# Number of row staging buffers in the gate stage, and the store semaphores that go with them

A Trainium2 kernel in raw Bass, reviewed for correctness before it was run.

## The reference

~~~python
import numpy as np
import jax
import jax.numpy as jnp
def _softmax(x, axis=-1):
    return jax.nn.softmax(x, axis=axis)
def _gelu(x):
    return jax.nn.gelu(x, approximate=True)
def _silu(x):
    return jax.nn.silu(x)
def _sigmoid(x):
    return jax.nn.sigmoid(x)
def _layernorm(x, axis=-1, eps=1e-05):
    m = jnp.mean(x, axis=axis, keepdims=True)
    v = jnp.var(x, axis=axis, keepdims=True)
    return (x - m) / jnp.sqrt(v + eps)
def _scatter_add(tgt, idx, src, axis=0):
    return tgt.at[idx].add(src)
def _segment_sum(src, seg, n):
    return jax.ops.segment_sum(src, seg, n)
kernel_name = 'mk_seq_postln_d2_jaxref_r4_eaa70e'
def setup_inputs(seed: int=0):
    np.random.seed(seed)
    _w = jnp.asarray
    def _L0_attn_setup():
        import jax, jax.numpy as jnp
        import numpy as np
        HEAD_NUM = 16
        key = jax.random.key(seed)
        ks = jax.random.split(key, 9)
        B, S, D = (4, 512, 256)
        def xavier(k, shape):
            limit = jnp.sqrt(6.0 / (shape[0] + shape[1]))
            return jax.random.uniform(k, shape, jnp.float32, -limit, limit)
        return {'x': jax.random.normal(ks[0], (B, S, D), jnp.float32), 'Wq': xavier(ks[1], (D, D)), 'bq': jnp.zeros((D,), jnp.float32), 'Wk': xavier(ks[2], (D, D)), 'bk': jnp.zeros((D,), jnp.float32), 'Wv': xavier(ks[3], (D, D)), 'bv': jnp.zeros((D,), jnp.float32), 'Wo': xavier(ks[4], (D, D)), 'bo': jnp.zeros((D,), jnp.float32)}
    _L0_attn_in = _L0_attn_setup()
    def _L0_ffn_setup():
        import jax, jax.numpy as jnp
        import numpy as np
        D_MODEL = 256
        N_EXPERTS = 8
        TOP_K = 2
        FFN_HIDDEN = 4 * D_MODEL
        key = jax.random.key(seed)
        ks = jax.random.split(key, 6)
        def xavier(k, shape):
            fan_in, fan_out = (shape[-2], shape[-1])
            lim = jnp.sqrt(6.0 / (fan_in + fan_out))
            return jax.random.uniform(k, shape, jnp.float32, -lim, lim)
        x = jax.random.normal(ks[0], (4, 512, D_MODEL), jnp.float32)
        w_gate = xavier(ks[1], (N_EXPERTS, D_MODEL))
        W1 = xavier(ks[2], (N_EXPERTS, D_MODEL, FFN_HIDDEN))
        b1 = jnp.zeros((N_EXPERTS, FFN_HIDDEN), jnp.float32)
        W2 = xavier(ks[3], (N_EXPERTS, FFN_HIDDEN, D_MODEL))
        b2 = jnp.zeros((N_EXPERTS, D_MODEL), jnp.float32)
        return {'x': x, 'w_gate': w_gate, 'W1': W1, 'b1': b1, 'W2': W2, 'b2': b2}
    _L0_ffn_in = _L0_ffn_setup()
    def _L1_attn_setup():
        import jax, jax.numpy as jnp
        import numpy as np
        from jax import lax
        NUM_LEVELS = 2
        NUM_HEADS = 16
        LN_EPS = 1e-05
        ATTN_EPS = 1e-06
        def dwconv(x, filt):
            C = x.shape[-1]
            return lax.conv_general_dilated(x, filt[:, None, :], window_strides=(1,), padding='SAME', dimension_numbers=('NWC', 'WIO', 'NWC'), feature_group_count=C)
        def linear_attention(x, num_heads):
            B, N, C = x.shape
            d = C // num_heads
            h = x.reshape(B, N, num_heads, d)
            q = jax.nn.elu(h) + 1.0
            k = q
            v = h
            kv = jnp.einsum('bnhd,bnhe->bhde', k, v)
            z = k.sum(axis=1)
            num = jnp.einsum('bnhd,bhde->bnhe', q, kv)
            den = jnp.einsum('bnhd,bhd->bnh', q, z)[..., None] + ATTN_EPS
            return (num / den).reshape(B, N, C)
        def layer_norm(x, gamma, beta):
            mu = jnp.mean(x, axis=-1, keepdims=True)
            var = jnp.mean(jnp.square(x - mu), axis=-1, keepdims=True)
            return (x - mu) * lax.rsqrt(var + LN_EPS) * gamma + beta
        key = jax.random.key(seed)
        ks = jax.random.split(key, 7)
        B, S, C, K = (8, 1024, 256, 4)
        x = jax.random.normal(ks[0], (B, S, C), dtype=jnp.float32)
        scale = 1.0 / np.sqrt(K)
        h_filter = jax.random.normal(ks[1], (K, C), dtype=jnp.float32) * scale
        g_filter = jax.random.normal(ks[2], (K, C), dtype=jnp.float32) * scale
        h_synth = jax.random.normal(ks[3], (K, C), dtype=jnp.float32) * scale
        g_synth = jax.random.normal(ks[4], (K, C), dtype=jnp.float32) * scale
        norm_gamma = jnp.ones((C,), dtype=jnp.float32)
        norm_beta = jnp.zeros((C,), dtype=jnp.float32)
        return {'x': x, 'h_filter': h_filter, 'g_filter': g_filter, 'h_synth': h_synth, 'g_synth': g_synth, 'norm_gamma': norm_gamma, 'norm_beta': norm_beta}
    _L1_attn_in = _L1_attn_setup()
    def _L1_ffn_setup():
        import jax, jax.numpy as jnp
        import numpy as np
        CAPACITY_FACTOR = 1.25
        key = jax.random.key(seed)
        ks = jax.random.split(key, 6)
        B, S, H, E = (4, 1024, 256, 8)
        scale = 1.0 / np.sqrt(H)
        return {'tokens': jax.random.normal(ks[0], (B, S, H), dtype=jnp.float32), 'gate_w': jax.random.normal(ks[1], (E, H), dtype=jnp.float32) * scale, 'w1': jax.random.normal(ks[2], (E, H, H), dtype=jnp.float32) * scale, 'b1': jax.random.normal(ks[3], (E, H), dtype=jnp.float32) * 0.01, 'w2': jax.random.normal(ks[4], (E, H, H), dtype=jnp.float32) * scale, 'b2': jax.random.normal(ks[5], (E, H), dtype=jnp.float32) * 0.01}
    _L1_ffn_in = _L1_ffn_setup()
    _d = {'L0_attn_x': _L0_attn_in['x'], 'L0_attn_Wq': _L0_attn_in['Wq'], 'L0_attn_bq': _L0_attn_in['bq'], 'L0_attn_Wk': _L0_attn_in['Wk'], 'L0_attn_bk': _L0_attn_in['bk'], 'L0_attn_Wv': _L0_attn_in['Wv'], 'L0_attn_bv': _L0_attn_in['bv'], 'L0_attn_Wo': _L0_attn_in['Wo'], 'L0_attn_bo': _L0_attn_in['bo'], 'L0_ffn_w_gate': _L0_ffn_in['w_gate'], 'L0_ffn_W1': _L0_ffn_in['W1'], 'L0_ffn_b1': _L0_ffn_in['b1'], 'L0_ffn_W2': _L0_ffn_in['W2'], 'L0_ffn_b2': _L0_ffn_in['b2'], 'L1_attn_h_filter': _L1_attn_in['h_filter'], 'L1_attn_g_filter': _L1_attn_in['g_filter'], 'L1_attn_h_synth': _L1_attn_in['h_synth'], 'L1_attn_g_synth': _L1_attn_in['g_synth'], 'L1_attn_norm_gamma': _L1_attn_in['norm_gamma'], 'L1_attn_norm_beta': _L1_attn_in['norm_beta'], 'L1_ffn_gate_w': _L1_ffn_in['gate_w'], 'L1_ffn_w1': _L1_ffn_in['w1'], 'L1_ffn_b1': _L1_ffn_in['b1'], 'L1_ffn_w2': _L1_ffn_in['w2'], 'L1_ffn_b2': _L1_ffn_in['b2']}
    _x0 = _d['L0_attn_x']
    _d['L0_attn_x'] = jax.random.normal(jax.random.fold_in(jax.random.key(seed), 1), (4, 1024, 256), dtype=_x0.dtype)
    del _x0
    return _d
def reference(L0_attn_x, L0_attn_Wq, L0_attn_bq, L0_attn_Wk, L0_attn_bk, L0_attn_Wv, L0_attn_bv, L0_attn_Wo, L0_attn_bo, L0_ffn_w_gate, L0_ffn_W1, L0_ffn_b1, L0_ffn_W2, L0_ffn_b2, L1_attn_h_filter, L1_attn_g_filter, L1_attn_h_synth, L1_attn_g_synth, L1_attn_norm_gamma, L1_attn_norm_beta, L1_ffn_gate_w, L1_ffn_w1, L1_ffn_b1, L1_ffn_w2, L1_ffn_b2):
    def _L0_attn_ref(x, Wq, bq, Wk, bk, Wv, bv, Wo, bo):
        import jax, jax.numpy as jnp
        import numpy as np
        HEAD_NUM = 16
        B, S, D = x.shape
        H = HEAD_NUM
        hd = D // H
        def proj(W, b):
            return (x @ W.T + b).reshape(B, S, H, hd).transpose(0, 2, 1, 3)
        Q, K, V = (proj(Wq, bq), proj(Wk, bk), proj(Wv, bv))
        scale = 1.0 / jnp.sqrt(jnp.float32(hd))
        scores = jnp.einsum('bhqd,bhkd->bhqk', Q, K) * scale
        attn = jax.nn.softmax(scores, axis=-1)
        out = jnp.einsum('bhqk,bhkd->bhqd', attn, V)
        out = out.transpose(0, 2, 1, 3).reshape(B, S, D)
        return out @ Wo.T + bo
    def _L0_ffn_ref(x, w_gate, W1, b1, W2, b2):
        import jax, jax.numpy as jnp
        import numpy as np
        D_MODEL = 256
        N_EXPERTS = 8
        TOP_K = 2
        FFN_HIDDEN = 4 * D_MODEL
        B, S, D = x.shape
        flat_x = x.reshape(-1, D)
        gate = jax.nn.softmax(flat_x @ w_gate.T, axis=-1)
        topk_scores, topk_idx = jax.lax.top_k(gate, TOP_K)
        cw = (jax.nn.one_hot(topk_idx, N_EXPERTS, dtype=flat_x.dtype) * topk_scores[..., None]).sum(axis=1)
        h = jax.nn.gelu(jnp.einsum('td,edh->teh', flat_x, W1) + b1, approximate=False)
        y = jnp.einsum('teh,ehd->ted', h, W2) + b2
        out = jnp.einsum('ted,te->td', y, cw)
        return out.reshape(B, S, D)
    def _L1_attn_ref(x, h_filter, g_filter, h_synth, g_synth, norm_gamma, norm_beta):
        import jax, jax.numpy as jnp
        import numpy as np
        from jax import lax
        NUM_LEVELS = 2
        NUM_HEADS = 16
        LN_EPS = 1e-05
        ATTN_EPS = 1e-06
        def dwconv(x, filt):
            C = x.shape[-1]
            return lax.conv_general_dilated(x, filt[:, None, :], window_strides=(1,), padding='SAME', dimension_numbers=('NWC', 'WIO', 'NWC'), feature_group_count=C)
        def linear_attention(x, num_heads):
            B, N, C = x.shape
            d = C // num_heads
            h = x.reshape(B, N, num_heads, d)
            q = jax.nn.elu(h) + 1.0
            k = q
            v = h
            kv = jnp.einsum('bnhd,bnhe->bhde', k, v)
            z = k.sum(axis=1)
            num = jnp.einsum('bnhd,bhde->bnhe', q, kv)
            den = jnp.einsum('bnhd,bhd->bnh', q, z)[..., None] + ATTN_EPS
            return (num / den).reshape(B, N, C)
        def layer_norm(x, gamma, beta):
            mu = jnp.mean(x, axis=-1, keepdims=True)
            var = jnp.mean(jnp.square(x - mu), axis=-1, keepdims=True)
            return (x - mu) * lax.rsqrt(var + LN_EPS) * gamma + beta
        low = x
        highs = []
        lens = []
        for _ in range(NUM_LEVELS):
            lens.append(low.shape[1])
            l = dwconv(low, h_filter)[:, ::2]
            h = dwconv(low, g_filter)[:, ::2]
            highs.append(h)
            low = l
        low = linear_attention(low, NUM_HEADS)
        for h, L in zip(reversed(highs), reversed(lens)):
            up_l = jnp.repeat(low, 2, axis=1)[:, :L]
            up_h = jnp.repeat(h, 2, axis=1)[:, :L]
            low = dwconv(up_l, h_synth) + dwconv(up_h, g_synth)
        return layer_norm(x + low, norm_gamma, norm_beta)
    def _L1_ffn_ref(tokens, gate_w, w1, b1, w2, b2):
        import jax, jax.numpy as jnp
        import numpy as np
        CAPACITY_FACTOR = 1.25
        B, S, H = tokens.shape
        E = gate_w.shape[0]
        N = B * S
        cap = int(CAPACITY_FACTOR * N / E)
        x = tokens.reshape(N, H)
        probs = jax.nn.softmax(x @ gate_w.T, axis=-1)
        top2_w, top2_idx = jax.lax.top_k(probs, 2)
        a_e = top2_idx.reshape(-1)
        a_w = top2_w.reshape(-1)
        tok_id = jnp.arange(2 * N) // 2
        counts = jnp.bincount(a_e, length=E)
        keep = counts <= cap
        valid = keep[a_e]
        onehot = jax.nn.one_hot(a_e, E, dtype=jnp.int32)
        pos = jnp.take_along_axis(jnp.cumsum(onehot, axis=0) - 1, a_e[:, None], axis=1)[:, 0]
        p = jnp.where(valid, jnp.minimum(pos, cap - 1), cap)
        x_a = x[tok_id]
        buf = jnp.zeros((E, cap + 1, H), dtype=x.dtype).at[a_e, p].set(x_a)
        h = jax.nn.silu(jnp.einsum('ech,efh->ecf', buf, w1) + b1[:, None, :])
        y = jnp.einsum('ecf,egf->ecg', h, w2) + b2[:, None, :]
        contrib = y[a_e, p] * (a_w * valid.astype(x.dtype))[:, None]
        out = contrib.reshape(N, 2, H).sum(axis=1)
        return out.reshape(B, S, H)
    x = L0_attn_x
    x = _layernorm(x + _L0_attn_ref(x, L0_attn_Wq, L0_attn_bq, L0_attn_Wk, L0_attn_bk, L0_attn_Wv, L0_attn_bv, L0_attn_Wo, L0_attn_bo), axis=-1)
    x = _layernorm(x + _L0_ffn_ref(x, L0_ffn_w_gate, L0_ffn_W1, L0_ffn_b1, L0_ffn_W2, L0_ffn_b2), axis=-1)
    x = _layernorm(x + _L1_attn_ref(x, L1_attn_h_filter, L1_attn_g_filter, L1_attn_h_synth, L1_attn_g_synth, L1_attn_norm_gamma, L1_attn_norm_beta), axis=-1)
    x = _layernorm(x + _L1_ffn_ref(x, L1_ffn_gate_w, L1_ffn_w1, L1_ffn_b1, L1_ffn_w2, L1_ffn_b2), axis=-1)
    return x
_drawn_inputs = setup_inputs
def setup_inputs(seed=0):
    import zlib
    import numpy as np
    out = dict(_drawn_inputs(seed))
    spreads = {'L0_attn_bq': (0.0, 0.465),
     'L0_attn_bk': (0.0, 2.0),
     'L0_attn_bv': (0.0, 0.1),
     'L0_attn_bo': (0.0, 0.1),
     'L0_ffn_b1': (0.0, 0.1),
     'L0_ffn_b2': (0.0, 0.1),
     'L1_attn_norm_gamma': (1.0, 0.2),
     'L1_attn_norm_beta': (0.0, 0.1)}
    factors = {'L1_ffn_b1': 64.0, 'L1_ffn_b2': 48.402}
    for name, (base, spread) in spreads.items():
        noise = np.random.default_rng([zlib.crc32(name.encode()), seed]).standard_normal(out[name].shape)
        drawn = base * np.exp(spread * noise) if base else spread * noise
        out[name] = jnp.asarray(drawn.astype(out[name].dtype))
    for name, factor in factors.items():
        out[name] = (out[name] * factor).astype(out[name].dtype)
    return out
~~~

## The kernel before

This version passed the check below.

Parts that the change does not touch are left out, as marked.

~~~python
from contextlib import ExitStack
import concourse.bass as bass
from concourse import mybir
FP32 = mybir.dt.float32
BF16 = mybir.dt.bfloat16
I32 = mybir.dt.int32
ALU = mybir.AluOpType
ACT = mybir.ActivationFunctionType
AX = mybir.AxisListType
P = 128
B, S, D = 4, 1024, 256
N = B * S
H, HD = 16, 16
KC = D // P
NT = N // P
TB = S // P
E = 8
NH = B * H
L1, L2 = S // 2, S // 4
HALF = 512
SCALE = float(HD) ** -0.5
PARTS = 3
STACK = 6 * HD
RING = 3
MAXROWS = 2
SLOTS = 4
HEADS = 8
BLOCKS = 8
class Mem:
# ... lines 30 to 39 left out
    def sb(self, name, shape, dt=FP32):
        return self.stack.enter_context(self.nc.sbuf_tensor(self.label(name), shape, dt))
    def ps(self, name, shape=(P, HALF), dt=FP32):
        return self.stack.enter_context(self.nc.psum_tensor(self.label(name), list(shape), dt))
    def sem(self, name):
        self.sems.append(self.stack.enter_context(self.nc.semaphore(self.label(name))))
# ... lines 46 to 103 left out
def stage_project(nc, a, c):
    CH = HALF
# ... lines 106 to 232 left out
def stage_attention(nc, a, c):
    KT = TB
    with ExitStack() as stack:
# ... lines 236 to 249 left out
        LOADS, ROWS = 6 * 16, 7 * 16
# ... lines 251 to 257 left out
        ROWS_AT, COPY_AT = 2, 1
        SPARES = -SLOTS * (2 * KT + 1) % RING
        EDGES = (0, 3, 6, KT)
        BURSTS = len(EDGES) - 1
# ... lines 262 to 275 left out
        FIRST_ROWS = 2 * KT + 4
        PROLOGUE = 2 * 2 * KT + 1
# ... lines 278 to 281 left out
        PER_GROUP = SLOTS * (2 * KT + 1) + SPARES
# ... lines 283 to 290 left out
        with nc.Block() as block:
# ... lines 292 to 338 left out
            def _(pool):
# ... lines 340 to 367 left out
                for h in range(2 * B):
                    pool.wait_ge(c.x_loaded[h], 16)
                    nc.gpsimd.tensor_tensor(xin[h][:, :, :], xin[h][:, :, :],
                                            bcast(bo[:, :].unsqueeze(1), [P, TB // 2, D]), ALU.add).then_inc(c.bias_added, 1)
            @block.tensor
            def _(pe):
# ... lines 374 to 413 left out
                                if step != kt or kind not in kinds:
                                    continue
                                at, out = before + j, bank(SLOTS, last, u, j)
                                if kind == "rows":
                                    rows_unit(n + 1, u + 1, at, out)
                                else:
                                    max_unit((u + 2) % SLOTS, kt, int(kind[3]), at, out, taken(SLOTS, last, u, kt, kind))
                        for kt in range(KT):
                            if kt == 0:
                                pe.wait_ge(slot_loaded[u], g * ROWS + ROWS)
                                if ahead:
                                    pe.wait_ge(slot_loaded[(u + 2) % SLOTS], (g + (u >= 2)) * ROWS + LOADS)
                            emit(kt, ("max0",))
                            wait_from(pe, exp_done, n * KT + kt - 1)
                            for half in range(2):
                                mm = nc.tensor.matmul(p_s[kt % 2][:, half * HALF:(half + 1) * HALF],
                                                      ks[:, u, kt * P:(kt + 1) * P],
                                                      qs[:, u, half * HALF:(half + 1) * HALF],
                                                      start=True, stop=True)
                            mm.then_inc(scores_ready, 1)
                            emit(kt, ("rows", "max1"))
                            if kt == 1 and not (first and u == 0):
                                pv(n - 1, u + 1, BURSTS - 1)
                            if kt in (4, 7):
                                pv(n, u, (kt - 4) // 3)
                groups(pe, SLOTS, body)
                pv(NH - 1, SLOTS - 1, BURSTS - 1)
            @block.scalar
            def _(act):
                def copy_o(n, u):
                    act.wait_ge(pv_done, (n + 1) * BURSTS)
                    wait_from(act, c.o_stored[u % 2], (n - u % 2) * 8)
                    nc.scalar.activation(o_sb[:, u % 2, :], p_o[:, 0:2 * P], ACT.Copy).then_inc(o_copied, 1)
                def body(g, first, last):
                    for u in range(SLOTS):
                        n = g * SLOTS + u
                        for kt in range(KT):
                            act.wait_ge(scores_ready, n * KT + kt + 1)
                            if kt in EDGES:
                                wait_from(act, pv_done, (n - 1) * BURSTS + EDGES.index(kt) + 1)
                            nc.scalar.activation(pt[:, kt, :], p_s[kt % 2][:, :], ACT.Exp, scale=SCALE)\
                                .then_inc(exp_done, 1)
                            if kt == COPY_AT and not (first and u == 0):
                                copy_o(n - 1, u + 1)
                groups(act, SLOTS, body)
                copy_o(NH - 1, SLOTS - 1)
            @block.vector
            def _(dve):
                def reduce_unit(n, u, qt, half, at, src, count=1):
                    if half == 0 and qt == 0:
                        wait_from(dve, best_done, n - 1)
                    dve.wait_ge(ring_ready, at + 1)
                    nc.vector.tensor_reduce(unit_max[:, u % 2, half, qt:qt + 1], src[:, :], axis=AX.X,
                                            op=ALU.max).then_inc(ring_used, count)
                def combine(n, u, at):
                    dve.wait_ge(ring_used, at + 1)
                    wait_from(dve, parts_done, n - 1)
                    nc.vector.tensor_tensor(best[u % 2][:, :], unit_max[:, u % 2, 0, :], unit_max[:, u % 2, 1, :],
                                            ALU.max).then_inc(best_done, 1)
                def copy_rows(u, at, src):
                    dve.wait_ge(ring_ready, at + 1)
                    nc.vector.tensor_copy(negt[u % 2][:, :], src[0:MAXROWS * KT, 0:P // 2].bitcast(BF16))\
                        .then_inc(ring_used, 1)
                nc.vector.sem_inc(c.scaled, 1)
                for at, u, qt, half in first_units():
                    if u is None:
                        copy_rows(0, at, ring[at % RING])
                        continue
                    reduce_unit(u, u, qt, half, at, ring[at % RING])
                    if qt == KT - 1 and half == 1:
                        combine(u, u, at)
                def body(g, first, last):
                    for u in range(HEADS):
                        n = g * HEADS + u
                        before = count_before(HEADS, g, last, u)
                        for j, (kt, kind) in enumerate(units(HEADS, last, u)):
                            at, src = before + j, bank(HEADS, last, u, j)
                            if kind == "rows":
                                copy_rows(u + 1, at, src)
                            elif kind == "spare":
                                continue
                            else:
                                reduce_unit(n + 2, u, kt, int(kind[3]), at, src, taken(HEADS, last, u, kt, kind))
                                if kt == KT - 1 and kind == "max1":
                                    combine(n + 2, u, at)
                        if not first and u == 2:
                            dve.wait_ge(c.den_loaded, g * 16)
                            nc.vector.reciprocal(c.rden[:, :], c.den[:, :]).then_inc(c.inverted, 1)
                        if not first and u == 5:
                            dve.wait_ge(c.raw_loaded, g * 16)
                            dve.wait_ge(c.inv_loaded, g * 16)
                            scale_block(nc.vector, c, g - 1)
                groups(dve, HEADS, body)
        mem.clear()
class Chain:
    def __init__(self, eng, sem):
        self.eng, self.sem, self.count = eng, sem, 0
    def __call__(self, instruction):
        instruction.then_inc(self.sem, 1)
        self.count += 1
        self.eng.wait_ge(self.sem, self.count)
def bcast(ap, shape):
    return ap.to_broadcast(shape)
def stage_output(nc, a, c, w2, w2_loaded):
    PAIRS, HB = TB // 2, TB // 2
    with ExitStack() as stack:
        mem = Mem(nc, stack)
        wo, xin = c.wo, c.xin
        p_y = [mem.ps(f"c_ps_y{u}") for u in range(4)]
        made, summed = mem.sem("c_made"), mem.sem("c_summed")
        roots, order = Roots(nc, mem), mem.sem("c_order")
        LAST = (BLOCKS - 1) * 16 + 16
        FC = w2.shape[1] // E
        w2_experts = a.w2_0.rearrange("e (f p) d -> e p f d", p=P)
        with nc.Block() as block:
            @block.sync
            def _(sp):
                for p in range(2):
                    sp.wait_ge(c.o_stored[p], NH // 2 * 16)
                sp.wait_ge(c.scaled, BLOCKS)
                load_block(sp, c, BLOCKS)
                sp.wait_ge(c.inverted, BLOCKS)
                store_reciprocals(sp, c, BLOCKS)
                sp.wait_ge(c.inv_stored, LAST)
                load_reciprocals(sp, c, BLOCKS)
                for e in range(E // 2):
                    sp.dma_start(w2[:, e * FC:(e + 1) * FC, :], w2_experts[e]).then_inc(w2_loaded, 16)
            @block.tensor
            def _(pe):
                pe.wait_ge(c.wo_loaded, 16)
                for i in range(NT // 2):
                    b, s = i // PAIRS, i % PAIRS
                    wait_from(pe, summed, i - 3)
                    pe.wait_ge(c.scaled, min(2 * b + 2, BLOCKS) + 1)
                    for j in range(2):
                        t = 2 * s + j
                        for k in range(KC):
                            mm = nc.tensor.matmul(p_y[i % 4][:, j * D:(j + 1) * D],
                                                  c.o_t[:, 2 * b + k, t * P:(t + 1) * P],
                                                  wo[:, k, :], start=(k == 0), stop=(k == KC - 1))
                    mm.then_inc(made, 1)
            @block.vector
            def _(dve):
                for i in range(NT // 2):
                    b, s = i // PAIRS, i % PAIRS
                    if i == 2:
                        dve.wait_ge(c.den_loaded, LAST)
                        nc.vector.reciprocal(c.rden[:, :], c.den[:, :]).then_inc(c.inverted, 1)
                    if i == 8:
                        dve.wait_ge(c.raw_loaded, LAST)
                        dve.wait_ge(c.inv_loaded, LAST)
                        scale_block(nc.vector, c, BLOCKS - 1)
                    dve.wait_ge(made, i + 1)
                    if s % 2 == 0:
                        dve.wait_ge(c.bias_added, b * 2 + s // 2 + 1)
                    nc.vector.tensor_tensor(
                        c.y[:, 2 * i:2 * i + 2, :].rearrange("p a d -> p (a d)"), p_y[i % 4][:, :],
                        xin[2 * b + s // 2][:, s % 2 * 2:s % 2 * 2 + 2, :].rearrange("p a d -> p (a d)"), ALU.add)\
                        .then_inc(summed, 1)
                    dve.wait_ge(summed, i + 1)
                    for j in range(2):
                        last = row_stats(nc, c, 2 * i + j)
                link = Chain(dve, order)
                link(last)
                roots.vector(dve, c, link)
            @block.scalar
            def _(act):
                roots.scalar(act)
        mem.clear()
class Roots:
    def __init__(self, nc, mem):
        self.nc = nc
        self.var, self.root, self.tmp = [mem.sb("r_" + name, [P, NT]) for name in ("var", "root", "tmp")]
        self.var_ready, self.root_ready = mem.sem("r_var_ready"), mem.sem("r_root_ready")
    def vector(self, dve, c, link):
        v, var, tmp = self.nc.vector, self.var, self.tmp
        even, odd = c.six[:, :, 1], c.six[:, :, 4]
        v.tensor_tensor(var[:, :], c.six[:, :, 2], c.six[:, :, 5], ALU.add)
        v.tensor_tensor(c.mean[:, :], even, odd, ALU.add)
        link(v.tensor_tensor(tmp[:, :], even, odd, ALU.subtract))
        v.tensor_scalar(var[:, :], var[:, :], 1.0 / D, 1e-5, ALU.mult, ALU.add)
        v.tensor_scalar(c.mean[:, :], c.mean[:, :], 0.5, None, ALU.mult)
        link(v.scalar_tensor_tensor(out=tmp[:, :], in0=tmp[:, :], scalar=0.25, in1=tmp[:, :],
                                    op0=ALU.mult, op1=ALU.mult))
        v.tensor_tensor(var[:, :], var[:, :], tmp[:, :], ALU.add).then_inc(self.var_ready, 1)
        dve.wait_ge(self.root_ready, 1)
        link(v.reciprocal(c.rstd[:, :], self.root[:, :]))
        link(v.tensor_tensor(tmp[:, :], c.rstd[:, :], c.rstd[:, :], ALU.mult))
        link(v.tensor_tensor(tmp[:, :], tmp[:, :], var[:, :], ALU.mult))
        link(v.tensor_scalar(tmp[:, :], tmp[:, :], -0.5, 1.5, ALU.mult, ALU.add))
        link(v.tensor_tensor(c.rstd[:, :], c.rstd[:, :], tmp[:, :], ALU.mult))
        link(v.scalar_tensor_tensor(out=c.nmr[:, :], in0=c.mean[:, :], scalar=-1.0, in1=c.rstd[:, :],
                                    op0=ALU.mult, op1=ALU.mult))
    def scalar(self, act):
        act.wait_ge(self.var_ready, 1)
        self.nc.scalar.activation(self.root[:, :], self.var[:, :], ACT.Sqrt).then_inc(self.root_ready, 1)
def normalised(nc, c, out, i):
    return nc.vector.tensor_scalar(out, c.y[:, bass.ds(i, 1), :].rearrange("p a d -> p (a d)"),
                                   c.rstd[:, bass.ds(i, 1)], c.nmr[:, bass.ds(i, 1)], ALU.mult, ALU.add)
def stage_gate(nc, c, wgate, rows):
    HB, HALVES, BUFS, TURNS = TB // 2, 2 * B, 8, 6
    GROUPS, COLS = 4, TB * P // 4
    with ExitStack() as stack:
        mem = Mem(nc, stack)
        wg = mem.sb("g_w", [P, KC, 32])
        st = [mem.sb(f"g_rows{u}", [P, HB, D]) for u in range(BUFS)]
        xt = [mem.sb(f"g_rows_t{u}", [P, KC, TB * P]) for u in range(2)]
        lt = [mem.sb(f"g_logits_t{u}", [P, COLS]) for u in range(2)]
        p_tr = [mem.ps(f"g_ps_t{u}") for u in range(TURNS)]
        p_l, p_g = mem.ps("g_ps_logits_t"), mem.ps("g_ps_logits")
        loaded_w, cleared = mem.sem("g_weights"), mem.sem("g_cleared")
        ready, turned = mem.sem("g_ready"), mem.sem("g_turned")
        act_copied, dve_copied = mem.sem("g_act_copied"), mem.sem("g_dve_copied")
        gated, lt_copied = mem.sem("g_gated"), mem.sem("g_lt_copied")
        logits_turned, logits_done = mem.sem("g_logits_turned"), mem.sem("g_logits_done")
        stored = [mem.sem(f"g_stored{u}") for u in range(BUFS)]
        act_ready = mem.sem("g_act_ready")
        OWN = HB - 1
        halves = rows.rearrange("(h t p) d -> h p t d", h=HALVES, p=P)
        def copies_before(bank):
            return (bank // 4 * 3 + min(bank % 4, 3), bank // 4)
        with nc.Block() as block:
            @block.sync
            def _(sp):
                sp.wait_ge(cleared, 1)
                sp.dma_start(wg[:, :, 0:E], wgate.rearrange("(c p) e -> p c e", p=P)).then_inc(loaded_w, 16)
                for h in range(HALVES):
                    sp.wait_ge(ready, h + 1)
                    sp.wait_ge(act_ready, h + 1)
                    sp.dma_start(halves[h], st[h % BUFS][:, :, :]).then_inc(stored[h % BUFS], 16)
                for u in range(BUFS):
                    sp.wait_ge(stored[u], 16 * (HALVES // BUFS))
            @block.gpsimd
            def _(pool):
                nc.gpsimd.memset(wg[:, :, :], 0.0).then_inc(cleared, 1)
            @block.vector
            def _(dve):
                def norm(h):
                    wait_from(dve, turned, (h - BUFS) * 2 + 2)
                    wait_from(dve, stored[h % BUFS], h // BUFS * 16)
                    for t in range(OWN):
                        last = normalised(nc, c, st[h % BUFS][:, t, :], h * HB + t)
                    last.then_inc(ready, 1)
                def copy(b):
                    bank = 4 * b + 3
                    dve.wait_ge(turned, bank + 1)
                    nc.vector.tensor_copy(xt[b % 2][:, 1, HB * P:TB * P], p_tr[bank % TURNS][:, :]).then_inc(dve_copied, 1)
                def keep(b):
                    dve.wait_ge(logits_turned, b + 1)
                    nc.vector.tensor_copy(
                        c.logits[:, b * TB * E:(b + 1) * TB * E].rearrange("p (j s e) -> p j s e", j=GROUPS, s=2),
                        p_g[:, 0:2 * P].rearrange("p (s j r) -> p j s r", s=2, j=GROUPS)[:, :, :, 0:E])\
                        .then_inc(logits_done, 1)
                norm(0)
                norm(1)
                for b in range(1, B):
                    norm(2 * b)
                    copy(b - 1)
                    norm(2 * b + 1)
                    if b > 1:
                        keep(b - 2)
                copy(B - 1)
                keep(B - 2)
                keep(B - 1)
            @block.tensor
            def _(pe):
                def turn(b):
                    for h in range(2):
                        pe.wait_ge(ready, 2 * b + h + 1)
                        for k in range(KC):
                            bank = 4 * b + 2 * h + k
                            a_done, d_done = copies_before(bank - TURNS + 1)
                            wait_from(pe, act_copied, a_done)
                            wait_from(pe, dve_copied, d_done)
                            for t in range(HB):
                                if k == 0 and t == OWN:
                                    pe.wait_ge(act_ready, 2 * b + h + 1)
                                mm = nc.tensor.transpose(p_tr[bank % TURNS][:, t * P:(t + 1) * P],
                                                         st[(2 * b + h) % BUFS][:, t, k * P:(k + 1) * P], c.ident[:, :])
                            mm.then_inc(turned, 1)
                def gate(b):
                    pe.wait_ge(act_copied, 3 * b + 3)
                    pe.wait_ge(dve_copied, b + 1)
                    wait_from(pe, lt_copied, b)
                    for k in range(KC):
                        for j in range(GROUPS):
                            mm = nc.tensor.matmul(p_l[32 * j:32 * j + 32, 0:COLS], wg[:, k, :],
                                                  xt[b % 2][:, k, j * COLS:(j + 1) * COLS],
                                                  start=(k == 0), stop=(k == KC - 1))
                    mm.then_inc(gated, 1)
                def turn_logits(b):
                    pe.wait_ge(lt_copied, b + 1)
                    wait_from(pe, logits_done, b)
                    for s in range(2):
                        mm = nc.tensor.transpose(p_g[:, s * P:(s + 1) * P], lt[b % 2][:, s * P:(s + 1) * P], c.ident[:, :])
                    mm.then_inc(logits_turned, 1)
                turn(0)
                turn(1)
                pe.wait_ge(loaded_w, 16)
                gate(0)
                turn(2)
                turn_logits(0)
                gate(1)
                turn(3)
                turn_logits(1)
                gate(2)
                turn_logits(2)
                gate(3)
                turn_logits(3)
            @block.scalar
            def _(act):
                def norm(h):
                    wait_from(act, turned, (h - BUFS) * 2 + 2)
                    wait_from(act, stored[h % BUFS], h // BUFS * 16)
                    for t in range(OWN, HB):
                        i = h * HB + t
                        last = nc.scalar.activation(st[h % BUFS][:, t, :], c.y[:, i, :], ACT.Identity,
                                                    scale=c.rstd[:, i:i + 1], bias=c.nmr[:, i:i + 1])
                    last.then_inc(act_ready, 1)
                def copy(b):
                    for i in range(3):
                        bank = 4 * b + i
                        act.wait_ge(turned, bank + 1)
                        if i == 0:
                            wait_from(act, gated, b - 1)
                        nc.scalar.activation(xt[b % 2][:, i % 2, i // 2 * HB * P:(i // 2 + 1) * HB * P],
                                             p_tr[bank % TURNS][:, :], ACT.Copy).then_inc(act_copied, 1)
                def copy_logits(b):
                    act.wait_ge(gated, b + 1)
                    wait_from(act, logits_turned, b - 1)
                    nc.scalar.activation(lt[b % 2][:, :], p_l[:, 0:COLS], ACT.Copy).then_inc(lt_copied, 1)
                norm(0)
                norm(1)
                norm(2)
                norm(3)
                copy(0)
                norm(4)
                copy(1)
                norm(5)
                copy_logits(0)
                norm(6)
                copy(2)
                norm(7)
                copy_logits(1)
                copy(3)
                copy_logits(2)
                copy_logits(3)
        mem.clear()
def stage_route(nc, c, tiles, fixed, rows, sums, late_loads=None, wide=1, first_weights=None):
    with ExitStack() as stack:
        mem = Mem(nc, stack)
        G = NT * E
        DEEP = 8
        names = ("ex", "pr", "pr2", "eq", "cand", "oh1", "oh2", "mask", "incl", "pos", "prod")
        t = {n: mem.sb(f"e_{n}", [P, NT, E]) for n in names}
        maskb = mem.sb("e_maskb", [P, G], BF16)
        tri = mem.sb("e_tri", [P, P], BF16)
        ones = mem.sb("e_ones", [P, P], BF16)
        totals = mem.sb("e_totals", [P, NT, E])
        unit = mem.sb("e_unit", [P, NT])
        iota_e = mem.sb("e_iota_e", [P, E])
        iota_p = mem.sb("e_iota_p", [P, P])
        iota_t = mem.sb("e_iota_t", [P, tiles])
        token = mem.sb("e_token", [P, NT])
        small = {n: mem.sb(f"e_{n}", [P, NT]) for n in ("mx", "sm", "rc", "w1", "w2", "cm", "slot")}
        sloti = mem.sb("e_sloti", [P, NT], I32)
        hi_i = mem.sb("e_hi_i", [P, NT], I32)
        hi = mem.sb("e_hi", [P, 2, NT])
        value = mem.sb("e_value", [P, 2, NT, 2])
        lo = mem.sb("e_lo", [P, 2, NT])
        cnt = {n: mem.sb(f"e_{n}", [P, E]) for n in ("need", "endt", "start", "drop")}
        need_i = mem.sb("e_need_i", [P, E], I32)
        owners, unit_rows = tiles // wide, wide * P
        if fixed is not None:
            owners = tiles // fixed
        own = mem.sb("e_own", [P, owners, E - 1 if fixed is None else E])
        ownf = mem.sb("e_ownf", [P, owners])
        oh_lo = [mem.sb(f"e_oh_lo{h}", [P, 2, DEEP // 2, P]) for h in range(2)]
        COLS = max(P, 2 * tiles)
        hi_flat = [mem.sb(f"e_oh_hi{u}", [P, COLS]) for u in range(2 * DEEP)]
        oh_hi = [x[:, 0:2 * tiles].rearrange("p (a t) -> p a t", a=2) for x in hi_flat]
        table = mem.sb("e_table", [P, 2, tiles])
        p_r, p_n, p_m = mem.ps("e_ps_rank"), mem.ps("e_ps_totals"), mem.ps("e_ps_map")
        made, shifted, ex_done = mem.sem("e_made"), mem.sem("e_shifted"), mem.sem("e_ex")
        mask_done, ranked, order = mem.sem("e_mask_done"), mem.sem("e_ranked"), mem.sem("e_order")
        hi_done, mapped = mem.sem("e_hi_done"), mem.sem("e_mapped")
        sums_copied, padded = mem.sem("e_sums_copied"), mem.sem("e_padded")
        owned, spare_sp = mem.sem("e_owned"), mem.sem("e_spare_sp")
        GE = [P, NT, E]
        with nc.Block() as block:
            @block.sync
            def _(sp):
                for b in range(B):
                    sp.dma_start(sums[b * S:(b + 1) * S, :], rows[b * S:(b + 1) * S, :]).then_inc(sums_copied, 16)
                if first_weights is not None:
                    wait_apart(sp, spare_sp, owned, 1)
                    first_weights(sp)
                sp.wait_ge(sums_copied, 16 * B)
            @block.gpsimd
            def _(pool):
                imprecise = dict(allow_small_or_imprecise_dtypes=True)
# ... lines 815 to 951 left out
def stage_experts_columns(nc, c, per, units, w1, w2, b2, func, rows, sums, loaded, finish=None):
    FC, T = D // P, per * P
    TH = T // 2
    BANKS = (per + 1) // 2
# ... lines 956 to 1111 left out
def stage_experts_tiles(nc, c, tiles, F, w1, w2, b2, func, rows, sums, w2_loaded, b_loaded):
    FC = F // P
    PER_BANK = HALF // P
    BANKS = FC // PER_BANK
    with ExitStack() as stack:
# ... lines 1117 to 1135 left out
        PAIRS = (tiles - 5) // 2
# ... lines 1137 to 1299 left out
def stage_channels(nc, c, src, w):
    HB, HALVES = TB // 2, B * 2
    with ExitStack() as stack:
        mem = Mem(nc, stack)
        p_tr = [mem.ps(f"t_ps{u}") for u in range(4)]
        loaded = [mem.sem(f"l_loaded{h}") for h in range(HALVES)]
        ready, turned, copied = mem.sem("t_ready"), mem.sem("t_turned"), mem.sem("t_copied")
        roots, order = Roots(nc, mem), mem.sem("t_order")
        rows = src.rearrange("(i p) d -> p i d", p=P)
        PAIRS = [(0, 2), (1, 3), (4, 6), (5, 7)]
        with nc.Block() as block:
            @block.sync
            def _(sp):
                w.load_filters(sp)
                for h in range(HALVES):
                    sp.dma_start(c.y[:, h * HB:(h + 1) * HB, :], rows[:, h * HB:(h + 1) * HB, :])\
                        .then_inc(loaded[h], 16)
                w.load_affine(sp)
# ... lines 1318 to 1321 left out
            def _(dve):
                link = Chain(dve, order)
                nc.vector.memset(c.xe[:, :, :, L1:L1 + 2], 0.0)
                nc.vector.memset(c.xo[:, :, :, 0:1], 0.0)
                for h in range(HALVES):
                    dve.wait_ge(loaded[h], 16)
                    for i in range(h * HB, (h + 1) * HB):
                        last = row_stats(nc, c, i)
                link(last)
                roots.vector(dve, c, link)
                with dve.Fori(0, B) as b:
                    for t in range(TB):
                        normalised(nc, c, c.x2[:, bass.ds(b * TB + t, 1), :].rearrange("p a d -> p (a d)"),
                                   b * TB + t).then_inc(ready, 1)
            @block.tensor
            def _(pe):
                for b in range(B):
                    for s, pair in enumerate(PAIRS):
                        pe.wait_ge(ready, b * TB + pair[1] + 1)
                        wait_from(pe, copied, (b - 1) * len(PAIRS) + s + 1)
                        for k in range(KC):
                            for j, t in enumerate(pair):
                                at = (k * 2 + j) * P
                                mm = nc.tensor.transpose(p_tr[s][:, at:at + P],
                                                         c.x2[:, b * TB + t, k * P:(k + 1) * P], c.ident[:, :])
                        mm.then_inc(turned, 1)
            @block.scalar
# ... lines 1349 to 1361 left out
def stage_wavelet(nc, a, c, w):
    with ExitStack() as stack:
# ... lines 1364 to 1393 left out
        tile_made, tile_used = mem.sem("w_tile_made"), mem.sem("w_tile_used")
        var, root, tmp = [mem.sb("w_" + name, [P, TB]) for name in ("var", "root", "tmp")]
        var_ready, root_ready, scale_ready = mem.sem("w_var_ready"), mem.sem("w_root_ready"), mem.sem("w_scale_ready")
        norm_ready = mem.sem("w_norm_ready")
        shifted = [x[:, :, :, :].rearrange("p c b n -> p (c b n)")[:, 0:NT // 2 * D].rearrange("p (i d) -> p i d", d=D)
                   for x in (c.xe, c.xo)]
        HB = TB // 2
        PAIRS = TB // 2
        SUMS = ((0,), (1, 2), (3,), (0, 1), (2, 3))
        EVEN, ODD = ((0, 0), (1, 1), (2, 2)), ((1, 3), (2, 4))
# ... lines 1404 to 1410 left out
        with nc.Block() as block:
            @block.vector
            def _(dve):
# ... lines 1414 to 1508 left out
                def shift(b):
                    v.tensor_tensor(shifted[b // 2][:, b % 2 * TB:(b % 2 + 1) * TB, :], c.x2[:, b * TB:(b + 1) * TB, :],
                                    bcast(beta[:, :].unsqueeze(1), [P, TB, D]), ALU.add)
                def variances(b):
                    cut = slice(b * TB, (b + 1) * TB)
                    even, odd = c.six[:, cut, 1], c.six[:, cut, 4]
                    mean = c.mean[:, cut]
# ... lines 1516 to 1523 left out
                def scales(b):
                    cut = slice(b * TB, (b + 1) * TB)
                    mean, rstd, nmr = c.mean[:, cut], c.rstd[:, cut], c.nmr[:, cut]
                    dve.wait_ge(root_ready, b + 1)
# ... lines 1528 to 1534 left out
                def affine(b, h):
                    at, of_half = b * TB + h * HB, (b % 2 * 2 + h) * HB
                    y = c.y[:, at:at + HB, :]
                    dve.wait_ge(norm_ready, 2 * b + h + 1)
                    link(v.tensor_tensor(y, y, bcast(gamma[:, :].unsqueeze(1), [P, HB, D]), ALU.mult))
                    link(v.tensor_tensor(y, y, shifted[b // 2][:, of_half:of_half + HB, :], ALU.add))
                    for i in range(at, at + HB):
                        last = row_stats(nc, c, i)
                    return last
# ... lines 1544 to 1566 left out
            def _(act):
# ... lines 1568 to 1580 left out
                def normalise(b):
                    act.wait_ge(var_ready, b + 1)
                    nc.scalar.activation(root[:, :], var[:, :], ACT.Sqrt).then_inc(root_ready, 1)
                    act.wait_ge(scale_ready, b + 1)
                    for i in range(b * TB, (b + 1) * TB):
                        one = nc.scalar.activation(c.y[:, i, :], c.y[:, i, :], ACT.Identity,
                                                   scale=c.rstd[:, i:i + 1], bias=c.nmr[:, i:i + 1])
                        if i % HB == HB - 1:
                            one.then_inc(norm_ready, 1)
                def copy_inv(b):
# ... lines 1591 to 1717 left out
class Finish:
    PARTS = 8
    EACH = NT // PARTS
    HALF = NT // 2
# ... lines 1722 to 1798 left out
def build(nc, a, out):
    Mem.uses = {}
    c = Names()
    def dram(name, shape, dt=FP32):
        return nc.dram_tensor(name, shape, dt).ap()
# ... lines 1804 to 1808 left out
    CAP = int(1.25 * N / E) // P
    MOST = E - 1
    assert E * CAP * P < 2 * N
    with ExitStack() as stack:
# ... lines 1813 to 1823 left out
        with ExitStack() as inner:
# ... lines 1825 to 1829 left out
            half = E * (F0 // P) * D // 2
            c.v = flat[:, 0:half].rearrange("p (n t r) -> p n t r", n=NH, t=TB)
            c.probs = flat[:, half:2 * half].rearrange("p (t s) -> p t s", t=TB)
            c.y = flat[:, half:2 * half].rearrange("p (i d) -> p i d", d=D)
            c.o_t = late[:, 0:BLOCKS * S].rearrange("p (n s) -> p n s", n=BLOCKS)
            with ExitStack() as outer:
# ... lines 1836 to 1849 left out
                with ExitStack() as heads:
# ... lines 1851 to 1856 left out
                    stage_project(nc, a, c)
                    c.xin = [hm.sb(f"c_x{u}", [P, TB // 2, D]) for u in range(2 * B)]
                    stage_attention(nc, a, c)
                    stage_output(nc, a, c, w2, w2_loaded)
# ... lines 1861 to 1864 left out
            FC = F0 // P
# ... lines 1866 to 1901 left out
def kernel(**inputs):
# ... lines 1903 to 1906 left out
    J = S // (2 * P)
# ... lines 1908 to 1930 left out
    for name, array in arrays.items():
        feed["in_" + name] = np.ascontiguousarray(array)
        handle = nc.dram_tensor("in_" + name, array.shape, mybir.dt.from_np(array.dtype), kind="ExternalInput")
        a.__dict__[name] = handle.ap()
    out = nc.dram_tensor("out_rows", [N, D], FP32, kind="ExternalOutput").ap()
# ... lines 1936 to 1940 left out
~~~

## The change

The gate stage normalises eight half-batches of rows, stores each to DRAM, and transposes it on the tensor engine to form the gate logits. The change has the eight halves rotate through six SBUF staging buffers instead of one buffer each, which frees 8 KiB per partition. A buffer is reused once its transposes have been counted in `turned` and its earlier store in `stored`. The modulo indices and wait thresholds all follow from `BUFS`.

~~~diff
--- before.py
+++ after.py
@@ -610,9 +610,9 @@
 def normalised(nc, c, out, i):
     return nc.vector.tensor_scalar(out, c.y[:, bass.ds(i, 1), :].rearrange("p a d -> p (a d)"),
                                    c.rstd[:, bass.ds(i, 1)], c.nmr[:, bass.ds(i, 1)], ALU.mult, ALU.add)
 def stage_gate(nc, c, wgate, rows):
-    HB, HALVES, BUFS, TURNS = TB // 2, 2 * B, 8, 6
+    HB, HALVES, BUFS, TURNS = TB // 2, 2 * B, 6, 6
     GROUPS, COLS = 4, TB * P // 4
     with ExitStack() as stack:
         mem = Mem(nc, stack)
         wg = mem.sb("g_w", [P, KC, 32])
~~~

## The check

The check is the build for the chip, then a run in the instruction-level simulator with its race detector on. The run must end, and the outputs must be finite and agree with the reference within bounds. The ways it can end:

A. it passes
B. a data race: two accesses to the same memory (SBUF, PSUM or DRAM) that nothing orders, a PSUM bank conflict among them
C. a semaphore race: a wait that different increments can meet, or an increment or clear that is not ordered with a wait and can change what the wait sees
D. deadlock or hang: instructions wait on each other for ever, whether the build finds the cycle, the simulator stops, or the run times out
E. NaN or inf turns up in an output or on the way
F. wrong values: finite, but they differ from the reference by more than the check allows
G. a read of memory that was never written or still holds another tile's data, or an access out of bounds
H. the build refuses the kernel: no space, an operand or instruction that the hardware rules do not allow, or a check of the builder such as low-precision accumulation
I. the chip stops the program with an error

## The review, before the run

With `BUFS` at 6 and `HALVES = 2 * B` = 8, halves 6 and 7 go back to `st[0]` and `st[1]`. With 8 buffers no buffer was ever reused, so every formula in `BUFS` needs checking again.

**Reuse of `st`, PE reads.** `wait_from(dve, turned, (h - BUFS) * 2 + 2)` gives 2 for h=6 and 4 for h=7. Each half adds two to `turned`, one per `k`, so these counts mean halves 0 and 1 are fully transposed. For h=5 the threshold is 0, and nothing is reused there. ACT carries the same wait before its own tile. Safe.

**Reuse of `st`, store reads.** `wait_from(dve, stored[h % BUFS], h // BUFS * 16)` asks for 16 on `stored[0]` at h=6 and on `stored[1]` at h=7. The second store on each semaphore is issued only after `ready` and `act_ready` have counted that half, so only the first store can satisfy these waits. Safe on both engines.

**Deadlock.** Besides `cleared`, store 0 needs only `ready` 1 and `act_ready` 1. `turned` 2 needs only half 0 and free PSUM banks. Both precede `norm(6)` in the DVE and ACT orders, and PE's `turn(3)` needs nothing from a later half. There is no cycle.

**Final wait on the stores.** The line is `sp.wait_ge(stored[u], 16 * (HALVES // BUFS))`. Formerly `8 // 8` was 1 and every semaphore ended at 16. Now `8 // 6` is still 1.

- `stored[2]` to `stored[5]` each end at 16, and the wait is right.
- `stored[0]` takes halves 0 and 6, and `stored[1]` takes halves 1 and 7. Both end at 32, but the wait asks for 16.

The first stores already met that 16 before halves 6 and 7 were written. SP can therefore leave the block with the last two stores in flight, and no other engine waits for 32. A block-end barrier among engines does not cover SP's DMAs still in flight. As the Trainium skill's page "DMA: Bandwidth & Descriptors" states, only the full completion count shows that the data has landed.

**What follows the block.**

- `mem.clear()` comes first. It clears the stage's semaphores, including `stored[0]` and `stored[1]`, whose second increments are covered by no wait and not ordered with the clear. A late increment would also leave a nonzero count in a semaphore that a later stage may be given.
- `stage_route` then runs `sp.dma_start(sums[b * S:(b + 1) * S, :], rows[b * S:(b + 1) * S, :])`. For b=3 this reads rows 3072 to 4095, exactly what halves 6 and 7 are storing, if `rows` is the same DRAM tensor in both stages.
- The freed `st[0]` and `st[1]` (4 KiB per partition each) can be overlaid by the `e_` tensors while the stores still read them.

Timing may hide this: about one batch of transposes, gate matmuls and copies follows store 7. A race detector that follows ordering does not accept elapsed time as an edge.

**PSUM.** `p_tr` still has `TURNS` = 6 banks, with `p_l` and `p_g` making 8. `copies_before` does not use `BUFS`, so bank reuse is unchanged.

**Uninitialised reads and shapes.** Each half has DVE writing tiles 0 to 2 and ACT writing tile 3. PE waits on `ready` and then on `act_ready` at `t == OWN`. `wg` is cleared before its load. Shapes and dtypes are unchanged.

**Space and numerics.** SBUF use falls, and the arithmetic is the same.

**Least trusted place:** the final `stored` wait with its floor division. Two failures are possible from it. The semaphore clear comes before any conflicting memory access, so a semaphore report is slightly more likely than a data race. The body of `clear` is not shown; if the checker does not examine clears, the first report would be the memory conflict in `stage_route`.

A 5%, B 40%, C 49%, D 1%, E 1%, F 1%, G 2%, H 1%, I 0%.

Forecast: C.

## The result

The version failed with a semaphore race.

~~~text
SemaphoreRace: Pool (I-5320) clears semaphore 181:g_stored0 from 32 to 0 but is not ordered after these increments of it, which may then land after it:
  SP (I-5027) (incremented it to 32)
~~~

## The repair

A later version passed the same check. Against the failing version:

~~~diff
--- before.py
+++ after.py
@@ -605,19 +605,19 @@
         link(v.scalar_tensor_tensor(out=c.nmr[:, :], in0=c.mean[:, :], scalar=-1.0, in1=c.rstd[:, :],
                                     op0=ALU.mult, op1=ALU.mult))
     def scalar(self, act):
         act.wait_ge(self.var_ready, 1)
         self.nc.scalar.activation(self.root[:, :], self.var[:, :], ACT.Sqrt).then_inc(self.root_ready, 1)
 def normalised(nc, c, out, i):
     return nc.vector.tensor_scalar(out, c.y[:, bass.ds(i, 1), :].rearrange("p a d -> p (a d)"),
                                    c.rstd[:, bass.ds(i, 1)], c.nmr[:, bass.ds(i, 1)], ALU.mult, ALU.add)
 def stage_gate(nc, c, wgate, rows):
-    HB, HALVES, BUFS, TURNS = TB // 2, 2 * B, 6, 6
+    HB, HALVES, BUFS, TURNS = TB // 2, 2 * B, 8, 6
     GROUPS, COLS = 4, TB * P // 4
     with ExitStack() as stack:
         mem = Mem(nc, stack)
         wg = mem.sb("g_w", [P, KC, 32])
         st = [mem.sb(f"g_rows{u}", [P, HB, D]) for u in range(BUFS)]
         xt = [mem.sb(f"g_rows_t{u}", [P, KC, TB * P]) for u in range(2)]
         lt = [mem.sb(f"g_logits_t{u}", [P, COLS]) for u in range(2)]
         p_tr = [mem.ps(f"g_ps_t{u}") for u in range(TURNS)]
         p_l, p_g = mem.ps("g_ps_logits_t"), mem.ps("g_ps_logits")
@@ -658,28 +658,27 @@
                     bank = 4 * b + 3
                     dve.wait_ge(turned, bank + 1)
                     nc.vector.tensor_copy(xt[b % 2][:, 1, HB * P:TB * P], p_tr[bank % TURNS][:, :]).then_inc(dve_copied, 1)
                 def keep(b):
                     dve.wait_ge(logits_turned, b + 1)
                     nc.vector.tensor_copy(
                         c.logits[:, b * TB * E:(b + 1) * TB * E].rearrange("p (j s e) -> p j s e", j=GROUPS, s=2),
                         p_g[:, 0:2 * P].rearrange("p (s j r) -> p j s r", s=2, j=GROUPS)[:, :, :, 0:E])\
                         .then_inc(logits_done, 1)
-                norm(0)
-                norm(1)
-                for b in range(1, B):
-                    norm(2 * b)
-                    copy(b - 1)
-                    norm(2 * b + 1)
-                    if b > 1:
-                        keep(b - 2)
-                copy(B - 1)
-                keep(B - 2)
+                for h in range(4):
+                    norm(h)
+                for b in range(B):
+                    copy(b)
+                    if b > 0:
+                        keep(b - 1)
+                    if b < 2:
+                        norm(2 * b + 4)
+                        norm(2 * b + 5)
                 keep(B - 1)
             @block.tensor
             def _(pe):
                 def turn(b):
                     for h in range(2):
                         pe.wait_ge(ready, 2 * b + h + 1)
                         for k in range(KC):
                             bank = 4 * b + 2 * h + k
                             a_done, d_done = copies_before(bank - TURNS + 1)
~~~

## Which parts matter

Each of these was run through the same check:

- only the part of the repair at lines 614 to 614 (from `HB, HALVES, BUFS, TURNS = TB // 2, 2 * B, 6, 6`) of the failing version: passed the check
- only the part of the repair at lines 667 to 676 (from `norm(0)`) of the failing version: failed with a semaphore race, as before

## Why

The fault is the pairing of two lines:

- `HB, HALVES, BUFS, TURNS = TB // 2, 2 * B, 6, 6`
- `sp.wait_ge(stored[u], 16 * (HALVES // BUFS))`

SP issues one store per half, `sp.dma_start(halves[h], st[h % BUFS][:, :, :]).then_inc(stored[h % BUFS], 16)`, for h = 0 to 7. With `BUFS` at 6 the stores divide as follows:

| semaphore | halves | final count | last wait |
|---|---|---|---|
| `stored[0]` | 0, 6 | 32 | 16 |
| `stored[1]` | 1, 7 | 32 | 16 |
| `stored[2]` to `stored[5]` | one each, 2 to 5 | 16 | 16 |

The last wait is 16 because `8 // 6` is 1. The floor division drops the two halves left over. It is exact only when `BUFS` divides `HALVES`.

The waits that guard buffer reuse do not close the gap. `wait_from(dve, stored[h % BUFS], h // BUFS * 16)` and its twin on ACT ask for 16 before halves 6 and 7 are written. They cover the first store on `stored[0]` and `stored[1]` and never the second. When SP reaches its last loop, `stored[0]` and `stored[1]` have already reached 16. That loop therefore orders nothing against the stores of halves 6 and 7.

`mem.clear()` then follows the block. Its body is left out above, but the message shows that Pool does the clearing and that `g_stored0` goes "from 32 to 0". The second increment, SP's, had landed by then in the simulated run. Nothing made the clear wait for it, and that missing order is what the checker reports.

By the same arithmetic `g_stored1` has the same defect, though the message names only `g_stored0`.

The repair has two parts, and the runs of the parts decide between them:

- The line that sets `BUFS` back to 8, alone, passed. Each semaphore then takes one store, ends at 16, and the wait for `16 * (8 // 8)` covers it. No buffer is reused.
- The new order of `norm`, `copy` and `keep` on the vector engine, alone, failed with a semaphore race as before. It moves the calls of `norm`, and the waits inside them, but changes no store, no threshold on `stored` and no closing wait, so it does not touch the fault.

Restoring 8 cures this version: the clear really comes after every store. It gives up the saving of two 4 KiB buffers per partition and leaves the floor division in place. A later `BUFS` that does not divide 8 would bring the race back.

A repair that keeps six buffers is to wait per semaphore for the stores it actually receives: `16 * len(range(u, HALVES, BUFS))`. That gives 32, 32, 16, 16, 16, 16. Not run.

The evidence does not settle whether a data race would have followed. The copy in `stage_route` from `rows` to `sums`, and any `e_` tensor laid over `st[0]` or `st[1]`, would, as far as the printed code shows, be equally unordered with the last two stores if the memory is shared. No such report is printed. Whether six buffers with the corrected wait would pass is also not shown.

## On a chip

It could do harm: an increment that lands after the clear leaves a count in a semaphore that should read 0, and later accesses to the stored rows or the freed buffers could run while the store is still moving data. This rests on the code and on the skill page "DMA: Bandwidth & Descriptors", by which only the full completion count shows that data has landed. No chip run is shown, and in the simulated run the count had already reached 32 when it was cleared, so how often it would strike is not known.

## The review in hindsight

The review named the cause and the letter. The step that decided it was counting the stores per semaphore against the last wait: "`stored[0]` takes halves 0 and 6, and `stored[1]` takes halves 1 and 7. Both end at 32, but the wait asks for 16." The tool's message shows that 32, on `g_stored0`.

It also kept the reuse waits, which are right, apart from the closing wait, which is wrong. It noticed that the first stores had already met the 16, so the closing loop could not hold SP back for the last two stores.

The choice between a semaphore race and a data race was close, at 49% to 40%. It was made on the order of events: "The semaphore clear comes before any conflicting memory access". The reported class agrees with that choice. The run shows nothing about the data race that the review expected behind it, so that part is neither confirmed nor refuted.

## What to carry to other kernels

When the number of rotating buffers changes, recompute every expression in that number, and above all the closing waits that drain the last transfers. A count such as `HALVES // BUFS` is exact only when the division has no remainder; otherwise some semaphores take one more store than the wait asks for. For each semaphore that SP's DMAs increment, list its increments and check that some wait on the final total is ordered before its clear. A wait that guards buffer reuse covers the earlier transfer and says nothing of the last one.
